# Graph attention layer with token mixing and a feed-forward block

A Trainium2 kernel in raw Bass, and a series of changes to it. Each change is traced through the code, then its result is given.

The kernel runs three stages, `prologue`, `edges_and_mix` and `combine_and_ffn`, each a block with one instruction stream per engine, ordered by semaphores that `Count` turns into per-turn counts. The prologue projects 52 node tiles and stores `table_d` and `ssrc_d` in DRAM. The edge stage first handles 48 extra tiles and then walks 49 groups of 16 edge tiles in 13 turns: gpsimd gathers source scores through `idx`, vector compares `dstb` with `nodecol` to build the one-hot `st`, tensor multiplies it by `sd_nodes`, and scalar stores the transposed scores, with the `MIX` work interleaved. After the softmax over edges, a second loop of 52 turns gathers table rows for four tiles at a time, and vector builds `S` and `msg`, tensor sums them into PSUM and vector adds the result into `acc`. The last stage combines the parts, runs the feed-forward block and stores `out`.

## The inputs

The reference program's inputs, by name, type and shape:

~~~text
x: float32 [6250, 256]
src: int32 [100000]
dst: int32 [100000]
L0_gnn_W: float32 [256, 256]
L0_gnn_a_src: float32 [8, 32]
L0_gnn_a_dst: float32 [8, 32]
L0_gnn_gamma: float32 [256]
L0_gnn_beta: float32 [256]
L0_mix_w_qkv: float32 [768, 256, 5]
L0_mix_bn_gamma: float32 [768]
L0_mix_bn_beta: float32 [768]
L0_mix_w_dw: float32 [768, 1, 5]
L0_mix_w_pw: float32 [768, 32, 1]
L0_mix_w_res: float32 [256, 512, 1]
L0_mix_b_res: float32 [256]
L0_ffn_attention_mask: float32 [8, 1, 1, 512]
L0_ffn_wr: float32 [256, 1]
L0_ffn_br: float32 [1]
L0_ffn_w1: float32 [256, 1024]
L0_ffn_b1: float32 [1024]
L0_ffn_w2: float32 [1024, 256]
L0_ffn_b2: float32 [256]
~~~

## The kernel

This version passes the check below. Parts that the changes do not touch are left out, as marked.

~~~python
from contextlib import ExitStack
import numpy as np
import concourse.bass as bass
from concourse import mybir
F32 = mybir.dt.float32
I32 = mybir.dt.int32
ALU = mybir.AluOpType
ACT = mybir.ActivationFunctionType
P = 128
N = 6250
D = 256
KD = D // P
E = 100000
H = 8
HD = D // H
ROW = HD + 1
TAB = H * ROW
NT = -(-N // P)
BLK = 4
NB = -(-NT // BLK)
NTP = NB * BLK
ET = -(-E // (16 * P)) * 16
EG = 16
NG = ET // EG
VT = ET + NT - 1
VG = VT // EG
CH = VT * P // 16
NQ = 3 * D
QC = NQ // P
HF = 4 * D
HC = HF // P
PAD_DST = 1000000
BIG = 1.0e30
MAXN = float(np.float32(1.0 - 1e-5))
CAP = float(np.arctanh(np.float64(MAXN)))
MINN = 1e-15
KSEL = N // 2 - 1
assert VT % EG == 0 and VT == 832 and NTP * P == 512 * NB
class Count:
    def __init__(self, sem, per, by=1):
        self.sem, self.per, self.by = sem, per, by
    def wait(self, eng, i, c):
        eng.wait_ge(self.sem, (i * self.per + c) * self.by)
    def wait_before(self, eng, i, c):
        if not (isinstance(i, int) and i == 0):
            eng.wait_ge(self.sem, ((i - 1) * self.per + c) * self.by)
class Chain:
    def __init__(self, eng, sem):
        self.eng, self.sem, self.base, self.k = eng, sem, 0, 0
    def turn(self, i, per):
        self.base, self.k = self.start + i * per, 0
    def loop(self):
        self.start, self.base, self.k = self.base + self.k, self.base + self.k, 0
    def end(self, turns, per):
        assert self.k == per, (self.k, per)
        self.base, self.k = self.start + turns * per, 0
    def step(self, ins):
        ins.then_inc(self.sem, 1)
        self.k += 1
    def done(self):
        self.eng.wait_ge(self.sem, self.base + self.k)
    def do(self, ins):
        self.step(ins)
        self.done()
def turns(eng, n, body):
    body(0)
    if n > 1:
        with eng.Fori(1, n) as i:
            body(i)
def build(nc, A, out):
    with ExitStack() as ctx:
        def sb(name, shape, dt=F32):
            return ctx.enter_context(nc.sbuf_tensor(name, shape, dt))
        def sem(name):
            return ctx.enter_context(nc.semaphore(name))
        def dram(name, shape, dt=F32):
            return nc.dram_tensor(name, shape, dt).ap()
        table_d = dram("table_d", [NTP * P, TAB])
        ssrc_d = dram("ssrc_d", [NTP * P, H])
        xn_d = dram("xn_d", [NTP, P, D])
        fx_d = dram("fx_d", [NTP, P, D])
        sat_d = dram("sat_d", [H, VT, P])
        et_d = dram("et_d", [H, VT, P])
        pb = [ctx.enter_context(nc.psum_tensor(f"bank{i}", [P, 512], F32)) for i in range(8)]
        ident = sb("ident", [P, P])
        ones = sb("ones", [P, P])
        iota_f = sb("iota_f", [P, P])
        pcol = sb("pcol", [P, 2])
        src_sb = sb("src_sb", [P, VT + 2 * EG], I32)
        dst_f = sb("dst_f", [P, VT])
        nt_f = sb("nt_f", [P, VT])
        nodecol = sb("nodecol", [P, VT])
        nt_pack = sb("nt_pack", [1, VT // 4], I32)
        tau_i = sb("tau_i", [1, NT - 1], I32)
        never = sb("never", [P, NT - 1])
        sc = sb("sc", [P, 12, NTP])
        sd_nodes = sb("sd_nodes", [P, NTP, H])
        E_all = sb("E_all", [P, VT, H])
        idx = sb("idx", [P, 4, EG], I32)
        grab = sb("grab", [P, 4, EG, H])
        r1 = sb("r1", [P, NTP * D + 8])
        r2 = sb("r2", [P, CH + 8])
        r3 = sb("r3", [P, 14100])
        r4 = sb("r4", [P, 4640])
        xn = r1[:, 0:NTP * D].rearrange("p (t d) -> p t d", d=D)
        sde = r2[:, 0:CH].rearrange("p (t h) -> p t h", h=H)
        class Area:
            def __init__(self, region):
                self.region, self.at = region, 0
            def take(self, *shape, dt=F32):
                n = int(np.prod(shape))
                v = self.region[:, self.at:self.at + n]
                self.at += n
                if dt != F32:
                    v = v.bitcast(dt)
                if len(shape) == 2:
                    v = v.rearrange("p (a b) -> p a b", b=shape[1])
                elif len(shape) == 3:
                    v = v.rearrange("p (a b c) -> p a b c", b=shape[1], c=shape[2])
                return v
        prologue(nc, ctx, sem, locals())
        edges_and_mix(nc, ctx, sem, locals())
        combine_and_ffn(nc, ctx, sem, locals(), out)
def prologue(nc, ctx, sem, L):
    A, pb, ident, ones, xn, sc = L["A"], L["pb"], L["ident"], L["ones"], L["xn"], L["sc"]
    iota_f, pcol, dst_f, nt_f, nodecol = (L[k] for k in ("iota_f", "pcol", "dst_f", "nt_f", "nodecol"))
    area = L["Area"](L["r3"])
    W_sb = area.take(KD, D + 2 * H)
# ... lines 129 to 135 left out
    stats = area.take(NTP, 6)
    first_i = area.take(ET, dt=I32)
    cmp = area.take(ET)
    dst_i = area.take(VT, dt=I32)
    iota_i = area.take(P, dt=I32)
# ... lines 141 to 151 left out
    wa_ready = sem("wa_ready")
    xT_ready, xT_out = Count(sem("xT_ready"), 2), Count(sem("xT_out"), 2)
    proj_ready, proj_out = Count(sem("proj_ready"), 2), Count(sem("proj_out"), 2)
    stored = [Count(sem(f"row_stored{u}"), 2, 16) for u in range(2)]
    xn_stored = sem("xn_stored")
    squares, xr_ready = Count(sem("squares"), 2), Count(sem("xr_ready"), 2)
    cnt_ready, cnt_bc = sem("cnt_ready"), sem("cnt_bc")
    TURNS = NTP // 2
    XT = NTP // 4
    with nc.Block() as block:
        @block.sync
        def _(sp):
            for j in range(4):
                sp.dma_start(xn[:, j * XT:(j + 1) * XT, :],
                             A["x"].rearrange("(t p) d -> p t d", p=P)[:, j * XT:(j + 1) * XT, :]).then_inc(x_in[j], 16)
            sp.dma_start(W_sb[:, :, 0:D], A["W"].rearrange("(k p) n -> p k n", p=P)).then_inc(w_in, 16)
            for j, name in enumerate(("a_src", "a_dst")):
                sp.dma_start(a_sb[:, j, :], A[name].to_broadcast([P, D])).then_inc(w_in, 16)
            sp.dma_start(first_i, A["first"].to_broadcast([P, ET])).then_inc(edge_in, 16)
            sp.dma_start(dst_i, A["dst_cols"]).then_inc(edge_in, 16)
            sp.dma_start(L["src_sb"][:, :], A["src_cols"]).then_inc(edge_in, 16)
            def body(i):
                for u in range(2):
                    t = 2 * i + u
                    proj_out.wait(sp, i, u + 1)
                    sp.dma_start(L["table_d"][bass.ds(t * P, P), :], trow[:, u, :]).then_inc(stored[u].sem, 16)
                    sp.dma_start(L["ssrc_d"][bass.ds(t * P, P), :], srow[:, u, :]).then_inc(stored[u].sem, 16)
            turns(sp, TURNS, body)
            sp.wait_ge(xn_ready, NTP)
            sp.dma_start(L["xn_d"].rearrange("t p d -> p t d"), xn).then_inc(xn_stored, 16)
            sp.wait_ge(xn_stored, 16)
            for u in range(2):
                sp.wait_ge(stored[u].sem, TURNS * 32)
        @block.gpsimd
        def _(g):
            nc.gpsimd.memset(ones[:, :], 1.0).then_inc(const_set, 1)
            nc.gpsimd.memset(ident[:, :], 0.0).then_inc(const_set, 1)
            g.wait_ge(const_set, 2)
            nc.gpsimd.affine_select(out=ident[:, :], in_=ident[:, :], compare_op=ALU.not_equal, fill=1.0, base=0,
                                    pattern=[[-1, P]], channel_multiplier=1).then_inc(const_set, 1)
            nc.gpsimd.iota(iota_i, pattern=[[1, P]], base=0, channel_multiplier=0).then_inc(iota_set, 1)
            nc.gpsimd.iota(pcol_i, pattern=[[0, 1]], base=0, channel_multiplier=1).then_inc(iota_set, 1)
        @block.vector
        def _(v):
# ... lines 196 to 223 left out
            def body(i):
                for u in range(2):
                    t = 2 * i + u
                    proj_ready.wait(v, i, u + 1)
                    stored[u].wait_before(v, i, 2)
                    q = pb[2 + u]
                    nc.vector.tensor_copy(trow[:, u, :].rearrange("p (h r) -> p h r", r=ROW)[:, :, 0:HD],
                                          q[:, 0:D].rearrange("p (h d) -> p h d", h=H))
                    nc.vector.tensor_copy(L["sd_nodes"][:, bass.ds(t, 1), :],
                                          q[:, D + H:D + 2 * H].rearrange("p (o h) -> p o h", o=1))
                    nc.vector.tensor_copy(srow[:, u, :], q[:, D:D + H]).then_inc(proj_out.sem, 1)
# ... lines 235 to 240 left out
            ch.step(nc.vector.tensor_copy(pcol[:, 0:1], pcol_i))
            ch.do(nc.vector.tensor_scalar(nt_f[:, 0:ET], first_i, float(NT - 1), None, ALU.min))
            ch.step(nc.vector.tensor_copy(nt_f[:, ET:VT], iota_f[:, 1:NT]))
            ch.step(nc.vector.tensor_copy(dst_f[:, :], dst_i))
            ch.do(nc.vector.tensor_scalar(pcol[:, 1:2], pcol[:, 0:1], 1.0, None, ALU.add))
            ch.do(nc.vector.tensor_scalar(cmp, nt_f[:, 0:ET], pcol[:, 1:2], None, ALU.is_lt))
            ch.do(nc.vector.reduce_sum(cnt, cmp, mybir.AxisListType.X))
            nc.vector.tensor_scalar(cntd, ident[:, 0:NT - 1], cnt, None, ALU.mult).then_inc(cnt_ready, 1)
# ... lines 249 to 251 left out
            ch.do(nc.vector.tensor_scalar(tau_f, pb[4][:, 0:NT - 1], -1.0, 0.0, ALU.add, ALU.max))
            ch.step(nc.vector.tensor_copy(L["tau_i"][0:1, :], tau_f[0:1, :]))
            ch.do(nc.vector.tensor_scalar(nodecol[:, :], nt_f[:, :], float(P), pcol[:, 0:1], ALU.mult, ALU.add))
            ch.do(nc.vector.tensor_tensor(nodecol[:, ET:VT], nodecol[:, ET:VT], L["never"][:, :], ALU.add))
            four = nt_f[0:1, :].rearrange("p (k j) -> p k j", j=4)
            ch.do(nc.vector.tensor_scalar(pack_f[0:1, :], four[:, :, 3], float(NT), None, ALU.mult))
# ... lines 258 to 264 left out
        def _(s):
            s.wait_ge(var_ready, 1)
            nc.scalar.activation(sc[:, 4, :], sc[:, 3, :], ACT.Sqrt).then_inc(std_ready, 1)
            def body(i):
                for u in range(2):
                    t = 2 * i + u
                    s.wait_ge(xn_ready, t + 1)
                    xT_ready.wait_before(s, i, u + 1)
                    squares.wait_before(s, i, u + 1)
                    nc.scalar.activation(xr[:, u, :], xn[:, bass.ds(t, 1), :].rearrange("p o d -> p (o d)"),
                                         ACT.Copy).then_inc(xr_ready.sem, 1)
                for u in range(2):
                    t = 2 * i + u
                    xr_ready.wait(s, i, u + 1)
                    nc.scalar.activation(junk[:, u, :], xr[:, u, :], ACT.Square,
                                         accum_out=sc[:, 0, bass.ds(t, 1)]).then_inc(squares.sem, 1)
                for u in range(2):
                    xT_ready.wait(s, i, u + 1)
                    proj_ready.wait_before(s, i, u + 1)
                    nc.scalar.activation(xnT[:, u, :], pb[u][:, 0:D], ACT.Copy).then_inc(xT_out.sem, 1)
            turns(s, TURNS, body)
        @block.tensor
        def _(pe):
            pe.wait_ge(const_set, 3)
            pe.wait_ge(wa_ready, 1)
            def body(i):
                for u in range(2):
                    xr_ready.wait(pe, i, u + 1)
                    xT_out.wait_before(pe, i, u + 1)
                    for k in range(KD):
                        ins = nc.tensor.transpose(pb[u][:, k * P:(k + 1) * P],
                                                  xr[:, u, k * P:(k + 1) * P], ident[:, :])
                    ins.then_inc(xT_ready.sem, 1)
                for u in range(2):
                    xT_out.wait(pe, i, u + 1)
                    proj_out.wait_before(pe, i, u + 1)
                    for k in range(KD):
                        ins = nc.tensor.matmul(pb[2 + u][:, 0:D + 2 * H], xnT[:, u, k * P:(k + 1) * P], W_sb[:, k, :],
                                               start=k == 0, stop=k == KD - 1)
                    ins.then_inc(proj_ready.sem, 1)
            turns(pe, TURNS, body)
            pe.wait_ge(cnt_ready, 1)
            nc.tensor.matmul(pb[4][:, 0:NT - 1], ones[:, :], cntd, start=True, stop=True).then_inc(cnt_bc, 1)
def row_moments(nc, ch, stats, sc, T=NTP):
    v = nc.vector
# ... lines 310 to 317 left out
class Mix:
    DVE_STEPS = 32
# ... lines 320 to 364 left out
    def off(self, ap):
        return 2 * 0 + self._at(ap)
    def _at(self, ap):
        return KD * NQ + QC * P + 4 * D + P + D + 8 * QC + BLK + BLK * D + KD * 512
    def loads(self, sp):
        A = self.L["A"]
        sp.dma_start(self.wq, A["w_qkv"].rearrange("(k p) c -> p k c", p=P)).then_inc(self.w_in, 16)
        sp.dma_start(self.wres, A["w_res"].rearrange("(k p) c -> p k c", p=P)).then_inc(self.w_in, 16)
        sp.dma_start(self.brow, A["b_res"].to_broadcast([P, D])).then_inc(self.w_in, 16)
        for j, name in enumerate(("bn_gamma", "bn_beta", "w_dw")):
            sp.dma_start(self.bn[:, j, :], A[name]).then_inc(self.w_in, 16)
        sp.wait_ge(self.pw_zero, 2)
        for b in range(4):
            sp.dma_start(self.pwbd[32 * b:32 * b + 32, :, 32 * b:32 * b + 32],
                         A["w_pw"][32 * b:32 * b + 32]).then_inc(self.pw_in, 16)
    def pool_start(self):
        self.nc.gpsimd.memset(self.pwbd, 0.0).then_inc(self.pw_zero, 1)
        self.nc.gpsimd.memset(self.blk, 0.0).then_inc(self.pw_zero, 1)
# ... lines 383 to 461 left out
    def act_start(self, s):
        sc, act = self.sc, self.nc.scalar
        act.activation(sc[:, 5, :], sc[:, 0, :], ACT.Sqrt).then_inc(self.norm_root, 1)
        s.wait_ge(self.ratio, 1)
        act.activation(sc[:, 8, :], sc[:, 7, :], ACT.Ln).then_inc(self.logged, 1)
        s.wait_ge(self.var_set, 1)
        act.activation(self.bn[:, 4, :], self.bn[:, 4, :], ACT.Sqrt).then_inc(self.std_set, 1)
        s.wait_ge(self.bn_set, 1)
# ... lines 470 to 520 left out
    def pe(self, pe, i, q):
# ... lines 522 to 553 left out
        if q == 1:
            def key_sum(j, count):
                self.mm_out.wait(pe, i, count)
                mm(pb[j % 2][:, :], self.blk, self.hp[:, 2 + j % 2, :], start=True, stop=True).then_inc(self.ksum.sem, 1)
            key_sum(0, 2)
            key_sum(1, 2)
            for n in range(QC, 2 * QC):
                self.mm_out.wait(pe, i, n - 1)
                c = self.order[n - QC]
                mm(self.bank(n), self.pwbd[:, c, :], self.hp[:, c, :], start=True, stop=True).then_inc(self.mm_ready.sem, 1)
                if n > QC:
                    norm(n - 1)
# ... lines 566 to 635 left out
    def dve(self, ch, i, q):
        v, pb, rt = self.nc.vector, self.pb, self.rt
        rs = self.sc[:, 1, :]
        if q == 0:
            self.fx_stored.wait_before(v, i, 1)
            self.fx_sq.wait_before(v, i, 4)
            v.tensor_tensor(self.hrow, self.xn[:, bass.ds(4 * i, BLK), :],
                            rs[:, bass.ds(4 * i, BLK)].unsqueeze(2).to_broadcast([P, BLK, D]), ALU.mult)\
                .then_inc(self.hrow_ready.sem, 1)
        if q == 1:
# ... lines 646 to 700 left out
def edges_and_mix(nc, ctx, sem, L):
    A, pb, ident, ones, xn, sc = L["A"], L["pb"], L["ident"], L["ones"], L["xn"], L["sc"]
    iota_f, dst_f, nt_f, nodecol, E_all = (L[k] for k in ("iota_f", "dst_f", "nt_f", "nodecol", "E_all"))
    src_sb, idx, grab, sde, r1, r2, r3 = (L[k] for k in ("src_sb", "idx", "grab", "sde", "r1", "r2", "r3"))
    sat_d, et_d, tau_i = L["sat_d"], L["et_d"], L["tau_i"]
    TA = NB
    NX = NT - 1
    small = L["Area"](L["r4"])
    dstb = small.take(EG * P, dt=I32)
    st = small.take(EG, P)
    edge_pre = small.take(2, EG * H)
# ... lines 712 to 718 left out
    PR = 4
    TB = VT // (4 * PR)
    rows = r3[:, CH:CH + 4 * PR * TAB].rearrange("p (q e d) -> p q e d", q=4, e=PR)
    acc = r1[:, 0:NT * TAB].rearrange("p (t d) -> p t d", d=TAB)
    S = L["r4"][:, 0:2 * PR * P].rearrange("p (u e n) -> p u e n", u=2, e=PR)
    msg = L["r4"][:, 2 * PR * P:2 * PR * (P + TAB)].rearrange("p (u e d) -> p u e d", u=2, e=PR)
    etb = L["r4"][:, 0:1024].rearrange("p (u t e) -> p u t e", u=2, t=4)
    carry = L["r4"][:, 1024:2048].rearrange("p (j e) -> p j e", e=P)
    idx_in = [Count(sem(f"idx_in{q}"), 1, 16) for q in range(4)]
    grabbed = [Count(sem(f"grabbed{q}"), EG, 16) for q in range(4)]
    copied = [Count(sem(f"copied{q}"), 1, 16) for q in range(4)]
    gate = sem("gate")
    dst_in = Count(sem("dst_in"), 4, 16)
    st_built = Count(sem("st_built"), 4)
    sde_ready = Count(sem("sde_ready"), 4)
    sde_used = Count(sem("sde_used"), 4)
    score_ready = Count(sem("score_ready"), 4)
    scT_ready = Count(sem("scT_ready"), 4)
    scT_out = Count(sem("scT_out"), 4)
    sat_stored = [Count(sem(f"sat_stored{u}"), 2, 16) for u in range(2)]
    x_dst_in, x_cols_in = [sem(f"x_dst_in{j}") for j in range(3)], sem("x_cols_in")
    x_built, x_sde, x_used = sem("x_built"), sem("x_sde"), sem("x_used")
    dve2 = sem("dve2")
    dst_chunks_in, sat_in = sem("dst_chunks_in"), sem("sat_in")
    r2_free = sem("r2_free")
    diag_ready, diag_sum = sem("diag_ready"), sem("diag_sum")
    shifted, weighed, et_out = sem("shifted"), sem("weighed"), sem("et_out")
    et_in = [Count(sem(f"et_in{u}"), 1, 64) for u in range(2)]
    etT_ready, etT_out = Count(sem("etT_ready"), 2), Count(sem("etT_out"), 2)
    e_extra = sem("e_extra")
    bidx_in = [Count(sem(f"bidx_in{q}"), 1, 16) for q in range(4)]
    row_in = [Count(sem(f"row_in{q}"), PR, 16) for q in range(4)]
    msg_ready = Count(sem("msg_ready"), 4)
    summed = Count(sem("summed"), 4)
    added = Count(sem("added"), 4 * PR)
    acc_zero = sem("acc_zero")
    mixed = sem("mixed")
    MIX = Mix(nc, sem, L)
    PER_TURN = MIX.DVE_STEPS + 4
    def groups(i):
        return range(4) if not isinstance(i, int) or i < TA - 1 else range(NG - 4 * (TA - 1))
    def all_turns(eng, body):
        body(0)
        with eng.Fori(1, TA - 1) as i:
            body(i)
        body(TA - 1)
    with nc.Block() as block:
        @block.sync
        def _(sp):
            def extra(j):
                sp.dma_start(idx[:, j, :], src_sb[:, j * EG:(j + 1) * EG]).then_inc(idx_in[j].sem, 16)
            MIX.loads(sp)
            for q in range(4):
                extra(q)
            for j in range(3):
                if j:
                    sp.wait_ge(x_built, j)
                for e in range(EG):
                    n = j * EG + e
                    t = sp.value_load(tau_i[0:1, n:n + 1], min_val=0, max_val=ET - 1)
                    sp.dma_start(dstb[:, e * P:(e + 1) * P],
                                 A["dst_flat"][:, bass.ds(t * P, P)].to_broadcast([P, P])).then_inc(x_dst_in[j], 16)
                    sp.dma_start(src_sb[:, ET + n:ET + n + 1], src_sb[:, bass.ds(t, 1)]).then_inc(x_cols_in, 16)
                    sp.dma_start(dst_f[:, ET + n:ET + n + 1], dst_f[:, bass.ds(t, 1)]).then_inc(x_cols_in, 16)
            sp.wait_ge(x_built, 3)
            sp.dma_start(dstb, A["dst_flat"][:, 0:EG * P].to_broadcast([P, EG * P])).then_inc(dst_in.sem, 16)
            sp.wait_ge(x_cols_in, 2 * 16 * NX)
            def body(i):
                for q in groups(i):
                    g = 4 * i + q
                    if not (isinstance(g, int) and g == NG - 1):
                        st_built.wait(sp, i, q + 1)
                        sp.dma_start(dstb, A["dst_flat"][:, bass.ds((g + 1) * EG * P, EG * P)]
                                     .to_broadcast([P, EG * P])).then_inc(dst_in.sem, 16)
                    grabbed[q].wait(sp, i, EG)
                    sp.dma_start(E_all[:, bass.ds(g * EG, EG), :], grab[:, q, :, :]).then_inc(copied[q].sem, 16)
                    copied[q].wait(sp, i, 1)
                    sp.dma_start(idx[:, q, :], src_sb[:, bass.ds((g + 4) * EG, EG)]).then_inc(idx_in[q].sem, 16)
            all_turns(sp, body)
            for q in range(4):
                idx_in[q].wait(sp, TA if q < 1 else TA - 1, 1)
            for q in range(4):
                sp.dma_start(idx[:, q, 0:PR], src_sb[:, q * PR:(q + 1) * PR]).then_inc(bidx_in[q].sem, 16)
            sp.wait_ge(r2_free, 1)
            for h in range(H):
                sp.dma_start(dstx[16 * h:16 * (h + 1), :], A["dst_chunks"]).then_inc(dst_chunks_in, 16)
            for u in range(2):
                sp.wait_ge(sat_stored[u].sem, 16 * (NG + 1) // 2)
            sp.wait_ge(mixed, 1)
            sp.dma_start(score, sat_d.rearrange("h t e -> (h t e)").rearrange("(p f) -> p f", p=P)).then_inc(sat_in, 16)
            W4 = CH // 4
            for k in range(4):
                sp.wait_ge(weighed, k + 1)
                sp.dma_start(et_d.rearrange("h t e -> (h t e)").rearrange("(p f) -> p f", p=P)[:, k * W4:(k + 1) * W4],
                             score[:, k * W4:(k + 1) * W4]).then_inc(et_out, 16)
            sp.wait_ge(et_out, 64)
            for i in range(TA):
                u = i % 2
                if i > 1:
                    sp.wait_ge(etT_ready.sem, i - 1)
                for k in groups(i):
                    g = 4 * i + k
                    sp.dma_start(etb[:, u, k, :], et_d[:, g * EG:(g + 1) * EG, :].rearrange("h t e -> t h e"))\
                        .then_inc(et_in[u].sem, 16)
            sp.wait_ge(etT_out.sem, TA)
            for n in range(NX):
                t = sp.value_load(tau_i[0:1, n:n + 1], min_val=0, max_val=ET - 1)
                sp.dma_start(E_all[:, ET + n:ET + n + 1, :], E_all[:, bass.ds(t, 1), :]).then_inc(e_extra, 16)
            def second(i):
                for q in range(4):
                    msg_ready.wait(sp, i, q + 1)
                    if not (isinstance(i, int) and i == TB - 1):
                        sp.dma_start(idx[:, q, 0:PR], src_sb[:, bass.ds(((i + 1) * 4 + q) * PR, PR)])\
                            .then_inc(bidx_in[q].sem, 16)
            second(0)
            with sp.Fori(1, TB - 1) as i:
                second(i)
        @block.gpsimd
        def _(g_):
            MIX.pool_start()
            def body(i):
                for q in groups(i):
                    idx_in[q].wait(g_, i, 1)
                    g_.sem_inc(gate, 1)
                    for e in range(EG):
                        g_.indirect_dma_start(out=grab[:, q, e, :], out_offset=None, in_=L["ssrc_d"],
                                              in_offset=bass.IndirectOffsetOnAxis(ap=idx[:, q, e:e + 1], axis=0))\
                            .then_inc(grabbed[q].sem, 16)
            all_turns(g_, body)
            g_.wait_ge(mixed, 1)
            def second(i):
                for q in range(4):
                    bidx_in[q].wait(g_, i, 1)
                    g_.sem_inc(gate, 1)
                    for e in range(PR):
                        g_.indirect_dma_start(out=rows[:, q, e, :], out_offset=None, in_=L["table_d"],
                                              in_offset=bass.IndirectOffsetOnAxis(ap=idx[:, q, e:e + 1], axis=0))\
                            .then_inc(row_in[q].sem, 16)
            turns(g_, TB, second)
        @block.vector
        def _(v):
            ch = Chain(v, dve2)
            ch.do(nc.vector.memset(r2[:, :], 0.0))
            for j in range(3):
                v.wait_ge(x_dst_in[j], 16 * EG)
                nc.vector.tensor_tensor(st[:, :, :], dstb.rearrange("p (t e) -> p t e", e=P),
                                        nodecol[:, ET + j * EG:ET + (j + 1) * EG].unsqueeze(2).to_broadcast([P, EG, P]),
                                        ALU.is_equal).then_inc(x_built, 1)
                v.wait_ge(x_sde, j + 1)
                for e in range(EG):
                    n = j * EG + e
                    t = v.value_load(tau_i[0:1, n:n + 1], min_val=0, max_val=ET - 1)
                    ch.do(nc.vector.tensor_tensor(sde[:, bass.ds(t, 1), :], sde[:, bass.ds(t, 1), :],
                                                  pb[6][:, e * H:(e + 1) * H].rearrange("p (o h) -> p o h", o=1), ALU.add))
                v.sem_inc(x_used, 1)
            v.wait_ge(x_cols_in, 2 * 16 * NX)
            ch.do(nc.vector.scalar_tensor_tensor(dst_f[:, :], nt_f[:, :], -float(P), dst_f[:, :], ALU.mult, ALU.add))
            ch.do(nc.vector.tensor_tensor(dst_f[:, ET:VT], dst_f[:, ET:VT], L["never"][:, :], ALU.subtract))
            MIX.dve_start(ch)
            ch.loop()
            def body(i):
                ch.turn(i, PER_TURN)
                for q in groups(i):
                    u, g = q % 2, 4 * i + q
                    dst_in.wait(v, i, q + 1)
                    nc.vector.tensor_tensor(st[:, :, :], dstb.rearrange("p (t e) -> p t e", e=P),
                                            nodecol[:, bass.ds(g * EG, EG)].unsqueeze(2).to_broadcast([P, EG, P]),
                                            ALU.is_equal).then_inc(st_built.sem, 1)
                    MIX.dve(ch, i, q)
                    sde_ready.wait(v, i, q + 1)
                    copied[q].wait(v, i, 1)
                    if q >= 2:
                        scT_ready.wait(v, i, q - 1)
                    else:
                        scT_ready.wait_before(v, i, q + 3)
                    ep = edge_pre[:, u, :]
                    nc.vector.tensor_tensor(ep, E_all[:, bass.ds(g * EG, EG), :].rearrange("p t h -> p (t h)"),
                                            pb[6][:, u * P:(u + 1) * P], ALU.add).then_inc(sde_used.sem, 1)
                    sde_used.wait(v, i, q + 1)
                    ch.do(nc.vector.tensor_tensor(ep, ep, sde[:, bass.ds(g * EG, EG), :].rearrange("p t h -> p (t h)"),
                                                  ALU.add))
                    nc.vector.scalar_tensor_tensor(ep, ep, 0.2, ep, ALU.mult, ALU.max).then_inc(score_ready.sem, 1)
# ... lines 901 to 904 left out
            body(TA - 1)
            v.wait_ge(score_ready.sem, NG)
            v.sem_inc(r2_free, 1)
            MIX.rest(MIX.dve, ch, TA - 1, groups(TA - 1))
            v.wait_ge(mixed, 1)
            v.wait_ge(dst_chunks_in, 16 * H)
# ... lines 911 to 936 left out
            ch.do(nc.vector.tensor_tensor_scan(pre, fwd_neg, score, -BIG, ALU.add, ALU.max))
            across(0, pre[:, CH - 1:CH], col(0), same[:, 0:1], False)
            ch.do(nc.vector.tensor_tensor_scan(pre, fwd_neg, score, col(4), ALU.add, ALU.max))
            ch.do(nc.vector.tensor_tensor_scan(tmp[:, ::-1], bwd_neg[:, ::-1], pre[:, ::-1], -BIG, ALU.add, ALU.max))
            across(1, tmp[:, 0:1], col(1), same[:, CH:CH + 1], True)
            ch.do(nc.vector.tensor_tensor_scan(tmp[:, ::-1], bwd_neg[:, ::-1], pre[:, ::-1], col(5), ALU.add, ALU.max))
            W4 = CH // 4
# ... lines 944 to 955 left out
            v.wait_ge(acc_zero, 1)
            v.wait_ge(e_extra, 16 * NX)
            def add(i, q):
                nt4 = v.value_load(L["nt_pack"][0:1, bass.ds(i * 4 + q, 1)], min_val=0, max_val=NT ** 4 - 1)
                summed.wait(v, i, q + 1)
                for e in range(PR):
                    c = q * PR + e
                    nt = v.snap(nt4 % NT)
                    if e < PR - 1:
                        nt4 = v.snap(nt4 // NT)
                    if c:
                        added.wait(v, i, c)
                    else:
                        added.wait_before(v, i, 4 * PR)
                    a = acc[:, bass.ds(nt, 1), :]
                    nc.vector.tensor_tensor(a, a, pb[PR * (q % 2) + e][:, 0:TAB].rearrange("p (o d) -> p o d", o=1),
                                            ALU.add).then_inc(added.sem, 1)
            def second(i):
                for q in range(4):
                    u, t = q % 2, bass.ds((i * 4 + q) * PR, PR)
                    row_in[q].wait(v, i, PR)
                    if q >= 2:
                        summed.wait(v, i, q - 1)
                    else:
                        summed.wait_before(v, i, q + 3)
                    nc.vector.tensor_tensor(S[:, u, :, :], iota_f[:, :].unsqueeze(1).to_broadcast([P, PR, P]),
                                            dst_f[:, t].unsqueeze(2).to_broadcast([P, PR, P]), ALU.is_equal)
                    nc.vector.tensor_tensor(msg[:, u, :, :].rearrange("p e (h r) -> p (e h) r", r=ROW),
                                            rows[:, q, :, :].rearrange("p e (h r) -> p (e h) r", r=ROW),
                                            E_all[:, t, :].rearrange("p t h -> p (t h)").unsqueeze(2)
                                            .to_broadcast([P, PR * H, ROW]), ALU.mult).then_inc(msg_ready.sem, 1)
                    if q:
                        add(i, q - 1)
                    elif not (isinstance(i, int) and i == 0):
                        add(i - 1, 3)
            turns(v, TB, second)
            add(TB - 1, 3)
        @block.scalar
        def _(s):
            MIX.act_start(s)
            def body(i):
                for q in groups(i):
                    u, g = q % 2, 4 * i + q
                    MIX.act(s, i, q)
                    scT_ready.wait(s, i, q + 1)
                    if q < 2:
                        sat_stored[u].wait_before(s, i, 2)
                    else:
                        sat_stored[u].wait(s, i, 1)
                    nc.scalar.activation(satb[:, u, :], pb[7][:, u * P:(u + 1) * P], ACT.Copy).then_inc(scT_out.sem, 1)
                    scT_out.wait(s, i, q + 1)
                    s.dma_start(sat_d[:, bass.ds(g * EG, EG), :].rearrange("h t e -> t h e"),
                                satb[:, u, :]).then_inc(sat_stored[u].sem, 16)
            all_turns(s, body)
            s.dma_start(sat_d[:, ET:VT, :], A["zeros"]).then_inc(sat_stored[1].sem, 16)
            MIX.rest(MIX.act, s, TA - 1, groups(TA - 1))
            s.wait_ge(MIX.fx_stored.sem, 16 * NB)
            s.wait_ge(MIX.fx_sq.sem, 4 * NB)
            s.sem_inc(mixed, 1)
            for k in range(4):
                W4 = CH // 4
                s.wait_ge(shifted, k + 1)
                nc.scalar.activation(score[:, k * W4:(k + 1) * W4], score[:, k * W4:(k + 1) * W4], ACT.Exp)\
                    .then_inc(weighed, 1)
        @block.tensor
        def _(pe):
            for j in range(3):
                pe.wait_ge(x_built, j + 1)
                if j:
                    pe.wait_ge(x_used, j)
                for e in range(EG):
                    ins = nc.tensor.matmul(pb[6][:, e * H:(e + 1) * H], st[:, e, :], L["sd_nodes"][:, j * EG + e + 1, :],
                                           start=True, stop=True)
                ins.then_inc(x_sde, 1)
            pe.wait_ge(x_used, 3)
            MIX.pe_start(pe)
            def body(i):
                for q in groups(i):
                    u, g = q % 2, 4 * i + q
                    nts = []
                    for k in range(4):
                        t4 = pe.value_load(L["nt_pack"][0:1, bass.ds(g * 4 + k, 1)], min_val=0, max_val=NT ** 4 - 1)
                        for e in range(4):
                            nts.append(pe.snap(t4 % NT))
                            if e < 3:
                                t4 = pe.snap(t4 // NT)
                    st_built.wait(pe, i, q + 1)
                    if q:
                        sde_used.wait(pe, i, q)
                    else:
                        sde_used.wait_before(pe, i, 4)
                    for e in range(EG):
                        ins = nc.tensor.matmul(pb[6][:, u * P + e * H:u * P + (e + 1) * H], st[:, e, :],
                                               L["sd_nodes"][:, bass.ds(nts[e], 1), :], start=True, stop=True)
                    ins.then_inc(sde_ready.sem, 1)
                    MIX.pe(pe, i, q)
                    score_ready.wait(pe, i, q + 1)
                    if q:
                        scT_out.wait(pe, i, q)
                    else:
                        scT_out.wait_before(pe, i, 4)
                    nc.tensor.transpose(pb[7][:, u * P:(u + 1) * P], edge_pre[:, u, :], ident[:, :])\
                        .then_inc(scT_ready.sem, 1)
            all_turns(pe, body)
            MIX.rest(MIX.pe, pe, TA - 1, groups(TA - 1))
            for k in range(2):
                pe.wait_ge(diag_ready, k + 1)
                for j in range(3):
                    ins = nc.tensor.matmul(pb[5][:, j * P:(j + 1) * P], ones[:, :], carry[:, j, :], start=True, stop=True)
                ins.then_inc(diag_sum, 1)
            for i in range(TA):
# ... lines 1067 to 1073 left out
            def second(i):
                for q in range(4):
                    u = q % 2
                    msg_ready.wait(pe, i, q + 1)
                    if q >= 2:
                        added.wait(pe, i, (q - 1) * PR)
                    else:
                        added.wait_before(pe, i, (q + 3) * PR)
                    for e in range(PR):
                        ins = nc.tensor.matmul(pb[PR * u + e][:, 0:TAB], S[:, u, e, :], msg[:, u, e, :], start=True,
                                               stop=True)
                    ins.then_inc(summed.sem, 1)
            turns(pe, TB, second)
T2 = NT + 1
PAIRS = T2 // 2
FT = PAIRS // 2
CTRL_TIES = 6
def combine_and_ffn(nc, ctx, sem, L, out):
# ... lines 1092 to 1116 left out
    base, need, top = area.take(1), area.take(1), area.take(1)
    c = lambda name, per, by=1: Count(sem(name), per, by)
    w_in = sem("ffn_w_in")
    dve3 = sem("dve3")
# ... lines 1121 to 1134 left out
    NFB = (T2 + BLK - 1) // BLK
    def pairs(i):
        return (0, 1) if not isinstance(i, int) or i < FT else (0,)
    def all_pairs(eng, body):
        body(0)
# ... lines 1140 to 1142 left out
    def tiles(i):
        return range(BLK) if not isinstance(i, int) or i < NFB - 1 else range(T2 - BLK * (NFB - 1))
    def all_blocks(eng, body, between=None):
        body(0)
# ... lines 1147 to 1156 left out
    with nc.Block() as block:
        @block.sync
        def _(sp):
            def c1(i):
                for u in pairs(i):
                    c1_used.wait_before(sp, i, u + 1)
                    sp.dma_start(xb[:, u, :], L["xn_d"][bass.ds(4 * i + 2 * u, 2), :, :].rearrange("t p d -> p t d"))\
                        .then_inc(xn_in[u].sem, 16)
            all_pairs(sp, c1)
            sp.dma_start(w1, A["w1"].rearrange("(k p) n -> p k n", p=P)).then_inc(w_in, 16)
            sp.dma_start(w2, A["w2"].rearrange("(k p) n -> p k n", p=P)).then_inc(w_in, 16)
            for dst, name, n in ((grow, "gamma", D), (brow, "beta", D), (wrow, "wr", D), (b2row, "b2", D), (br, "br", 1)):
                sp.dma_start(dst, A[name].to_broadcast([P, n])).then_inc(w_in, 16)
            sp.dma_start(b1, A["b1"]).then_inc(w_in, 16)
            sp.wait_ge(c1_used.sem, PAIRS)
            def c2(i):
                for u in pairs(i):
                    c2_used.wait_before(sp, i, u + 1)
                    sp.dma_start(xb[:, u, :], A["x"].rearrange("(t p) d -> p t d", p=P)[:, bass.ds(4 * i + 2 * u, 2), :])\
                        .then_inc(xf_in[u].sem, 16)
                    sp.dma_start(fb[:, u, :], L["fx_d"][bass.ds(4 * i + 2 * u, 2), :, :].rearrange("t p d -> p t d"))\
                        .then_inc(xf_in[u].sem, 16)
            all_pairs(sp, c2)
            def store(i):
                n = len(tiles(i))
                final.wait(sp, i, n)
                sp.dma_start(out.rearrange("(t p) d -> p t d", p=P)[:, bass.ds(BLK * i, n), :],
                             acc[:, bass.ds(BLK * i, n), 0:D]).then_inc(out_stored, 16)
            all_blocks(sp, store)
            sp.wait_ge(out_stored, 16 * NFB)
        @block.gpsimd
        def _(g):
            g.memset(tri, 1.0).then_inc(tri_set, 1)
            g.wait_ge(tri_set, 1)
            g.affine_select(out=tri, in_=tri, compare_op=ALU.is_gt, fill=0.0, base=0, pattern=[[1, P]],
                            channel_multiplier=-1).then_inc(tri_set, 1)
            for k in range(9):
                g.wait_ge(counted, k + 1)
                g.partition_all_reduce(tot, cnt, P, bass.bass_isa.ReduceOp.add).then_inc(count_all, 1)
        @block.vector
        def _(v_):
# ... lines 1198 to 1212 left out
            def c1(i):
                ch.turn(i, 4)
                for u in pairs(i):
                    a = acc[:, t4(i, u), :]
                    ch.do(v.tensor_tensor(wk[:, u, :].rearrange("p (t h d) -> p t h d", h=H, d=HD),
                                          a.rearrange("p t (h r) -> p t h r", r=ROW)[:, :, :, 0:HD],
                                          rec[:, t4(i, u), :].unsqueeze(3).to_broadcast([P, 2, H, HD]), ALU.mult))
                    xn_in[u].wait(v_, i, 1)
                    ch.do(v.tensor_tensor(a[:, :, 0:D], two(wk[:, u, :]), two(xb[:, u, :]), ALU.add))
# ... lines 1222 to 1234 left out
            def c2(i):
                ch.turn(i, 16)
                for u in pairs(i):
# ... lines 1238 to 1242 left out
                    w = two(wk[:, u, :])
                    ch.do(v.tensor_tensor(w, w, grow.unsqueeze(1).to_broadcast([P, 2, D]), ALU.mult))
                    ch.do(v.tensor_tensor(w, w, brow.unsqueeze(1).to_broadcast([P, 2, D]), ALU.add))
                    v.tensor_scalar(ek[:, u, :], wk[:, u, :], 0.0, None, ALU.min).then_inc(c2_min.sem, 1)
# ... lines 1247 to 1400 left out
        def _(pe):
# ... lines 1402 to 1432 left out
            def count_ties():
                pe.wait_ge(tri_set, 2)
                pe.wait_ge(ties_ready, 1)
                mm(pb[6][:, 0:T2], tri, t0, start=True, stop=True)
                mm(pb[7][:, 0:T2], ones[:, :], t0, start=True, stop=True).then_inc(ties, 1)
            transposes(0)
            all_blocks(pe, ffn, count_ties)
def kernel(x, src, dst, L0_gnn_W, L0_gnn_a_src, L0_gnn_a_dst, L0_gnn_gamma, L0_gnn_beta, L0_mix_w_qkv,
# ... lines 1441 to 1444 left out
    def arr(a):
        return np.ascontiguousarray(a)
# ... lines 1447 to 1487 left out
    A = {}
    for name, a in arrays.items():
        A[name] = nc.dram_tensor(name, a.shape, mybir.dt.from_np(a.dtype), kind="ExternalInput").ap()
    out = nc.dram_tensor("out", [T2 * P, D], F32, kind="ExternalOutput").ap()
# ... lines 1492 to 1495 left out
~~~

## The check

Each version is built for the chip and then run in the instruction-level simulator with its race detector on. The run must end, and the outputs must be finite and agree with the reference within bounds. A version can fail by a data race (a PSUM bank conflict among them), a semaphore race, a deadlock, NaN or inf, wrong values, a read of memory that it has not written, or a refusal by the build. The simulator fills memory that was never written with NaN and refuses most reads of bytes that still belong to an earlier tile.

## Change 1, to the kernel above

~~~diff
--- before.py
+++ after.py
@@ -826,7 +826,7 @@
                 sp.dma_start(E_all[:, ET + n:ET + n + 1, :], E_all[:, bass.ds(t, 1), :]).then_inc(e_extra, 16)
             def second(i):
                 for q in range(4):
-                    msg_ready.wait(sp, i, q + 1)
+                    msg_ready.wait(sp, i, (q + 1) * PR)
                     if not (isinstance(i, int) and i == TB - 1):
                         sp.dma_start(idx[:, q, 0:PR], src_sb[:, bass.ds(((i + 1) * 4 + q) * PR, PR)])\
                             .then_inc(bidx_in[q].sem, 16)
@@ -835,7 +835,6 @@
                 second(i)
         @block.gpsimd
         def _(g_):
-            MIX.pool_start()
             def body(i):
                 for q in groups(i):
                     idx_in[q].wait(g_, i, 1)
~~~

The change makes the sync engine's `second` wait on `msg_ready` for `(q + 1) * PR` instead of `q + 1`, and removes the gpsimd call to `MIX.pool_start()`. Two things are to be checked: whether every `msg_ready` count that `second` awaits is reached without the index loads that follow it, and whether `pw_zero` reaches 2, with `pwbd` and `blk` zeroed, before `MIX.loads` and the matmuls need them.

`msg_ready` is `Count(sem("msg_ready"), 4)`, and vector's `second` adds 1 per `q`, four per turn. Sync's waits in turn 0 become 4, 8, 12 and 16. The 4 is met, because turn 0's index loads are issued ahead of `second(0)`. The 8 needs all of turn 1, whose `q = 1` gather uses the `idx` load that sync issues behind that very wait. This is a fault, but it lies in the second loop.

`pw_zero` is raised by the two memsets in `pool_start`, one for `pwbd` and one for `blk`. With the call gone neither is issued and the count stays at 0.

Sync enters `MIX.loads(sp)` first in this block and stops at `sp.wait_ge(self.pw_zero, 2)`, ahead of `extra(q)` and of the extra-tile loads. Gpsimd then waits on `idx_in[0]` for 16, vector on `x_dst_in[0]` for 256, and tensor on `x_built` for 1. All of them depend on sync, and sync depends on increments that are never issued. The block halts here, long before the `msg_ready` fault.

Verdict: it deadlocks.

Result: the version deadlocked.

~~~text
DeadlockException: Deadlock detected!
simulate(): machine quiescent with 44 timeline(s) still parked — deadlock:
  core 0 I-11209: parked on DeviceAcquire { device: Engine { engine: Activation, component: WAIT_STAGE }, role: OTHER, parts: DeviceParts { mask: 65535, mode: 0 } }
  core 0 I-2732: parked on SemWait { wait: SyncWait { sync_type: semaphore, id: 124, ant_name: Some("idx_in0"), wait_mode: sem_ge_imm, wait_value: Some(16), wait_reg: None }, receive_overhead_ns: 8 }
  core 0 I-3321: parked on SemWait { wait: SyncWait { sync_type: semaphore, id: 146, ant_name: Some("x_dst_in0"), wait_mode: sem_ge_imm, wait_value: Some(256), wait_reg: None }, receive_overhead_ns: 7 }
  core 0 I-3324: parked on DeviceAcquire { device: Engine { engine: DVE, component: WAIT_STAGE }, role: OTHER, parts: DeviceParts { mask: 65535, mode: 0 } }
[cut]
~~~

## Change 2, to the kernel above

~~~diff
--- before.py
+++ after.py
@@ -748,8 +748,8 @@
     e_extra = sem("e_extra")
     bidx_in = [Count(sem(f"bidx_in{q}"), 1, 16) for q in range(4)]
     row_in = [Count(sem(f"row_in{q}"), PR, 16) for q in range(4)]
-    msg_ready = Count(sem("msg_ready"), 4)
-    summed = Count(sem("summed"), 4)
+    msg_ready = Count(sem("msg_ready"), 4 * PR)
+    summed = Count(sem("summed"), 4 * PR)
     added = Count(sem("added"), 4 * PR)
     acc_zero = sem("acc_zero")
     mixed = sem("mixed")
@@ -826,7 +826,7 @@
                 sp.dma_start(E_all[:, ET + n:ET + n + 1, :], E_all[:, bass.ds(t, 1), :]).then_inc(e_extra, 16)
             def second(i):
                 for q in range(4):
-                    msg_ready.wait(sp, i, q + 1)
+                    msg_ready.wait(sp, i, (q + 1) * PR)
                     if not (isinstance(i, int) and i == TB - 1):
                         sp.dma_start(idx[:, q, 0:PR], src_sb[:, bass.ds(((i + 1) * 4 + q) * PR, PR)])\
                             .then_inc(bidx_in[q].sem, 16)
~~~

The change declares `msg_ready` and `summed` with `4 * PR` counts per turn and makes sync's `second` wait on `msg_ready` for `(q + 1) * PR`. Two things are to be checked: whether the vector and tensor engines increment these semaphores `4 * PR` times per turn, and whether each remaining wait on `msg_ready` or `summed` names a count that is reachable and covers the data it guards.

In vector's `second`, `msg_ready` is incremented once per `q`, on the multiply that writes `msg`. In tensor's `second`, `ins.then_inc(summed.sem, 1)` stands after the loop over `e`, so it too runs once per `q`. Each semaphore gains 4 per turn, while `4 * PR` makes every `wait` step by 16 per turn.

Turn 0 waits carry no turn offset, so vector completes its four groups and `msg_ready` is 4. Sync's `q = 0` wait for 4 passes, and the index load for turn 1 takes `bidx_in[0]` to 32. Gpsimd gathers, `row_in[0]` reaches 128, and vector builds turn 1's first `msg`, making the count 5.

Now the circle closes. Sync at `q = 1` waits for 8. Vector at `q = 1` waits for `row_in[1]` at 128 and sees 64. Gpsimd, which would add to it, waits for `bidx_in[1]` at 32 and sees 16, and that load sits behind sync's wait for 8.

Tensor is also out of step: its turn 1 wait is for 17, and all 52 turns give only 208 against a last wait of 820. Vector stops before that matters.

Verdict: it deadlocks.

Result: the version deadlocked.

~~~text
DeadlockException: Deadlock detected!
simulate(): machine quiescent with 5 timeline(s) still parked — deadlock:
  Core 0: SP waits for DVE, DVE waits for PL, PL waits for SP.
  The program has branches, so an instruction said to be still to come may never run.
  Core 0: SP is stuck at I-2665 (DMACopy, kernel.py:831): msg_ready (Sem175) is 5 and must be >= 8. DVE I-5220 (TensorTensor, kernel.py:983) adds 1 on each pass of its loop, and DVE is stuck in that loop at I-5300; 3 more instructions would add to it.
  Core 0: DVE is stuck at I-5300 (EventSemaphore, just before kernel.py:981): row_in1 (Sem172) is 64 and must be >= 128. PL I-3278 (DMACopy, kernel.py:854) would add 16, but comes 2 instructions after I-3275, where PL is stuck; 3 more instructions would add to it.
[cut]
~~~

## Change 3, to the kernel above

~~~diff
--- before.py
+++ after.py
@@ -786,10 +786,6 @@
             def body(i):
                 for q in groups(i):
                     g = 4 * i + q
-                    if not (isinstance(g, int) and g == NG - 1):
-                        st_built.wait(sp, i, q + 1)
-                        sp.dma_start(dstb, A["dst_flat"][:, bass.ds((g + 1) * EG * P, EG * P)]
-                                     .to_broadcast([P, EG * P])).then_inc(dst_in.sem, 16)
                     grabbed[q].wait(sp, i, EG)
                     sp.dma_start(E_all[:, bass.ds(g * EG, EG), :], grab[:, q, :, :]).then_inc(copied[q].sem, 16)
                     copied[q].wait(sp, i, 1)
@@ -996,6 +992,10 @@
             def body(i):
                 for q in groups(i):
                     u, g = q % 2, 4 * i + q
+                    if not (isinstance(g, int) and g == NG - 1):
+                        st_built.wait(s, i, q + 1)
+                        s.dma_start(dstb, A["dst_flat"][:, bass.ds((g + 1) * EG * P, EG * P)]
+                                    .to_broadcast([P, EG * P])).then_inc(dst_in.sem, 16)
                     MIX.act(s, i, q)
                     scT_ready.wait(s, i, q + 1)
                     if q < 2:
~~~

The change moves the per-group reload of `dstb` from the sync engine's `body` to the scalar engine's `body`, ahead of `MIX.act`. Two things are to be checked: whether the scalar engine's wait on `st_built` can always be met without scalar work queued behind it, and whether `dst_in`, now incremented from two queues, reaches each awaited count only when the matching `dstb` load has landed.

Scalar's wait at group (i, q) is for `st_built` 4i+q+1, raised by vector's comparison of `dstb` with `nodecol`. Scalar leaves the preceding group only past `scT_ready.wait(s, i, q + 1)`. Tensor raises that after `score_ready`, the closing vector step of that group, so vector already stands at the next build. That build waits for `dst_in`, whose load scalar issued one group before. For group 0 the load is sync's, behind `sp.wait_ge(x_built, 3)`, and `MIX.act_start` precedes scalar's loop. No scalar work behind the wait is needed.

Loads number 1 from sync and 48 from scalar, as `g == NG - 1` skips the last; 49 × 16 = 784 equals vector's final wait, (12 × 4 + 1) × 16.

The Trainium skill, in "DMA: Bandwidth & Descriptors", warns that two DMAs in flight on one semaphore can fill each other's counts. Here scalar's first load waits for `st_built` 1, which follows `dst_in` 16, the whole of sync's load. Each later load likewise follows the build that consumed its predecessor. One load is in flight at a time, so every count stands for landed data, and `dstb` is overwritten only after it was read.

Verdict: it passes the check.

Result: the version passed the check.
